# Column convolution regrouped by batch half, with new block layouts for its operands, PSUM tiles, host packing and unpacking

A Trainium2 kernel in Tile, reviewed for correctness before it was run.

## The reference

~~~python
import numpy as np
import jax
import jax.numpy as jnp
def _softmax(x, axis=-1):
    return jax.nn.softmax(x, axis=axis)
def _gelu(x):
    return jax.nn.gelu(x, approximate=True)
def _silu(x):
    return jax.nn.silu(x)
def _sigmoid(x):
    return jax.nn.sigmoid(x)
def _layernorm(x, axis=-1, eps=1e-5):
    m = jnp.mean(x, axis=axis, keepdims=True)
    v = jnp.var(x, axis=axis, keepdims=True)
    return (x - m) / jnp.sqrt(v + eps)
def _scatter_add(tgt, idx, src, axis=0):
    return tgt.at[idx].add(src)
def _segment_sum(src, seg, n):
    return jax.ops.segment_sum(src, seg, n)
kernel_name = 'mk_conv_seq_d2_conv_nhwc256_4ca787'
def setup_inputs(seed: int = 0):
    np.random.seed(seed)
    _w = jnp.asarray
    def _rec_inputs():
        import jax
        import jax.numpy as jnp
        _gk = jax.random.key(seed)
        x = -0.0003929 + 0.9999 * jax.random.normal(jax.random.fold_in(_gk, 1), (4, 64, 256, 256), jnp.float32)
        return x
    x = _rec_inputs()
    def _L0_conv_setup():
        import jax, jax.numpy as jnp
        import numpy as np
        import math
        B, D_MODEL, EMB, ORDER, SEQ = (4, 64, 33, 64, 256)
        TARGET, FAST_PCT, SLOW_PCT = (0.01, 0.3, 1.5)
        def _pos_emb(L, emb_dim):
            t = jnp.linspace(0.0, 1.0, L)[None, :, None]
            bands = (emb_dim - 1) // 2
            t_r = jnp.linspace(0.0, L - 1.0, L)[None, :, None]
            w = 2.0 * math.pi * t_r / L
            f = jnp.linspace(0.0001, bands - 1.0, bands)[None, None]
            zc = jnp.exp(-1j * f * w)
            z = jnp.concatenate([t, zc.real, zc.imag], axis=-1)
            return (z.astype(jnp.float32), t.astype(jnp.float32))
        def _implicit_filter(z, w1, b1, w2, b2, w3, b3, wo, freq, t, deltas):
            h = jnp.sin(freq * (z @ w1 + b1))
            h = jnp.sin(freq * (h @ w2 + b2))
            h = jnp.sin(freq * (h @ w3 + b3))
            h = h @ wo
            decay = jnp.exp(-t * jnp.abs(deltas))
            return h * decay
        key = jax.random.key(seed)
        ks = jax.random.split(key, 24)
        z, _ = _pos_emb(SEQ, EMB)
        def lin(k, fan_in, fan_out):
            return jax.random.normal(k, (fan_in, fan_out), jnp.float32) / np.sqrt(fan_in)
        inp = {'x': jax.random.normal(ks[0], (B, D_MODEL, SEQ, SEQ), jnp.float32), 'z': z, 'Xw1': lin(ks[1], EMB, ORDER), 'Xb1': jax.random.normal(ks[2], (ORDER,), jnp.float32) * 0.02, 'Xw2': lin(ks[3], ORDER, ORDER), 'Xb2': jax.random.normal(ks[4], (ORDER,), jnp.float32) * 0.02, 'Xw3': lin(ks[5], ORDER, ORDER), 'Xb3': jax.random.normal(ks[6], (ORDER,), jnp.float32) * 0.02, 'Xwo': lin(ks[7], ORDER, D_MODEL), 'Xfreq': jnp.ones((1, ORDER), jnp.float32), 'Yw1': lin(ks[8], EMB, ORDER), 'Yb1': jax.random.normal(ks[9], (ORDER,), jnp.float32) * 0.02, 'Yw2': lin(ks[10], ORDER, ORDER), 'Yb2': jax.random.normal(ks[11], (ORDER,), jnp.float32) * 0.02, 'Yw3': lin(ks[12], ORDER, ORDER), 'Yb3': jax.random.normal(ks[13], (ORDER,), jnp.float32) * 0.02, 'Ywo': lin(ks[14], ORDER, D_MODEL), 'Yfreq': jnp.ones((1, ORDER), jnp.float32), 'bias': jax.random.normal(ks[15], (D_MODEL,), jnp.float32), 'L': SEQ}
        return inp
    _L0_conv_all = _L0_conv_setup()
    _L0_conv_in = {k: v for k, v in _L0_conv_all.items() if k in ('z', 'Xw1', 'Xb1', 'Xw2', 'Xb2', 'Xw3', 'Xb3', 'Xwo', 'Xfreq', 'Yw1', 'Yb1', 'Yw2', 'Yb2', 'Yw3', 'Yb3', 'Ywo', 'Yfreq', 'bias', )}
    del _L0_conv_all
    def _L1_conv_setup():
        import jax, jax.numpy as jnp
        import numpy as np
        BN_EPS = 1e-05
        key = jax.random.key(seed)
        k1, k2 = jax.random.split(key)
        B, P, S, D = (8, 64, 256, 256)
        x = jax.random.normal(k1, (B, P, S, D), dtype=jnp.float32)
        std = np.sqrt(2.0 / (S * S)).astype(np.float32)
        weights = jax.random.normal(k2, (P, S, S), dtype=jnp.float32) * std
        gamma = jnp.ones((P,), dtype=jnp.float32)
        beta = jnp.zeros((P,), dtype=jnp.float32)
        return {'x': x, 'weights': weights, 'gamma': gamma, 'beta': beta}
    _L1_conv_all = _L1_conv_setup()
    _L1_conv_in = {k: v for k, v in _L1_conv_all.items() if k in ('weights', 'gamma', 'beta', )}
    del _L1_conv_all
    return {
        "x": x,
        "L0_conv_z": _L0_conv_in["z"],
        "L0_conv_Xw1": _L0_conv_in["Xw1"],
        "L0_conv_Xb1": _L0_conv_in["Xb1"],
        "L0_conv_Xw2": _L0_conv_in["Xw2"],
        "L0_conv_Xb2": _L0_conv_in["Xb2"],
        "L0_conv_Xw3": _L0_conv_in["Xw3"],
        "L0_conv_Xb3": _L0_conv_in["Xb3"],
        "L0_conv_Xwo": _L0_conv_in["Xwo"],
        "L0_conv_Xfreq": _L0_conv_in["Xfreq"],
        "L0_conv_Yw1": _L0_conv_in["Yw1"],
        "L0_conv_Yb1": _L0_conv_in["Yb1"],
        "L0_conv_Yw2": _L0_conv_in["Yw2"],
        "L0_conv_Yb2": _L0_conv_in["Yb2"],
        "L0_conv_Yw3": _L0_conv_in["Yw3"],
        "L0_conv_Yb3": _L0_conv_in["Yb3"],
        "L0_conv_Ywo": _L0_conv_in["Ywo"],
        "L0_conv_Yfreq": _L0_conv_in["Yfreq"],
        "L0_conv_bias": _L0_conv_in["bias"],
        "L1_conv_weights": _L1_conv_in["weights"],
        "L1_conv_gamma": _L1_conv_in["gamma"],
        "L1_conv_beta": _L1_conv_in["beta"],
    }
def reference(x, L0_conv_z, L0_conv_Xw1, L0_conv_Xb1, L0_conv_Xw2, L0_conv_Xb2, L0_conv_Xw3, L0_conv_Xb3, L0_conv_Xwo, L0_conv_Xfreq, L0_conv_Yw1, L0_conv_Yb1, L0_conv_Yw2, L0_conv_Yb2, L0_conv_Yw3, L0_conv_Yb3, L0_conv_Ywo, L0_conv_Yfreq, L0_conv_bias, L1_conv_weights, L1_conv_gamma, L1_conv_beta):
    import jax
    import jax.numpy as jnp
    def _L0_conv_ref(x, z, Xw1, Xb1, Xw2, Xb2, Xw3, Xb3, Xwo, Xfreq, Yw1, Yb1, Yw2, Yb2, Yw3, Yb3, Ywo, Yfreq, bias, L):
        import jax, jax.numpy as jnp
        import numpy as np
        import math
        B, D_MODEL, EMB, ORDER, SEQ = (4, 64, 33, 64, 256)
        TARGET, FAST_PCT, SLOW_PCT = (0.01, 0.3, 1.5)
        def _pos_emb(L, emb_dim):
            t = jnp.linspace(0.0, 1.0, L)[None, :, None]
            bands = (emb_dim - 1) // 2
            t_r = jnp.linspace(0.0, L - 1.0, L)[None, :, None]
            w = 2.0 * math.pi * t_r / L
            f = jnp.linspace(0.0001, bands - 1.0, bands)[None, None]
            zc = jnp.exp(-1j * f * w)
            z = jnp.concatenate([t, zc.real, zc.imag], axis=-1)
            return (z.astype(jnp.float32), t.astype(jnp.float32))
        def _implicit_filter(z, w1, b1, w2, b2, w3, b3, wo, freq, t, deltas):
            h = jnp.sin(freq * (z @ w1 + b1))
            h = jnp.sin(freq * (h @ w2 + b2))
            h = jnp.sin(freq * (h @ w3 + b3))
            h = h @ wo
            decay = jnp.exp(-t * jnp.abs(deltas))
            return h * decay
        d_model = x.shape[1]
        t = jnp.linspace(0.0, 1.0, L)[None, :, None].astype(jnp.float32)
        max_dec = math.log(TARGET) / FAST_PCT
        min_dec = math.log(TARGET) / SLOW_PCT
        deltas = jnp.linspace(min_dec, max_dec, d_model)[None, None].astype(jnp.float32)
        hx = _implicit_filter(z, Xw1, Xb1, Xw2, Xb2, Xw3, Xb3, Xwo, Xfreq, t, deltas)
        hy = _implicit_filter(z, Yw1, Yb1, Yw2, Yb2, Yw3, Yb3, Ywo, Yfreq, t, deltas)
        k = jnp.einsum('ijk,imk->ijmk', hx, hy)[0]
        k = jnp.transpose(k, (2, 0, 1))
        fft_size = 2 * L
        k_f = jnp.fft.rfft2(k, s=(fft_size, fft_size)) / fft_size
        u_f = jnp.fft.rfft2(x.astype(jnp.float32), s=(fft_size, fft_size))
        y = jnp.fft.irfft2(u_f * k_f, s=(fft_size, fft_size))[..., :L, :L]
        out = y + x * bias[:, None, None]
        return out.astype(x.dtype)
    def _L1_conv_ref(x, weights, gamma, beta):
        import jax, jax.numpy as jnp
        import numpy as np
        BN_EPS = 1e-05
        D = x.shape[-1]
        inv_dim = 1.0 / jnp.sqrt(jnp.asarray(D, dtype=x.dtype))
        scores = jnp.einsum('bpsd,bptd->bpst', x, x) * inv_dim
        red = jnp.sum(scores * weights[None], axis=-1, keepdims=True)
        y = x + red
        mean = jnp.mean(y, axis=(0, 2, 3), keepdims=True)
        var = jnp.var(y, axis=(0, 2, 3), keepdims=True)
        y_hat = (y - mean) * jax.lax.rsqrt(var + BN_EPS)
        return y_hat * gamma[None, :, None, None] + beta[None, :, None, None]
    def _gn(v, G=32, eps=1e-5):
        B_, H_, W_, C_ = v.shape
        g = v.reshape(B_, H_, W_, G, C_ // G)
        m = jnp.mean(g, axis=(1, 2, 4), keepdims=True)
        s = jnp.var(g, axis=(1, 2, 4), keepdims=True)
        return ((g - m) / jnp.sqrt(s + eps)).reshape(v.shape)
    def _ln_c(v, eps=1e-6):
        m = jnp.mean(v, axis=-1, keepdims=True)
        s = jnp.var(v, axis=-1, keepdims=True)
        return (v - m) / jnp.sqrt(s + eps)
    def _ln_t(v, eps=1e-5):
        m = jnp.mean(v, axis=-1, keepdims=True)
        s = jnp.var(v, axis=-1, keepdims=True)
        return (v - m) / jnp.sqrt(s + eps)
    def _to_tokens(v):
        B_, H_, W_, C_ = v.shape
        return v.reshape(B_, H_ * W_, C_)
    def _from_tokens(t, like):
        return t.reshape(like.shape)
    x = _L0_conv_ref(x, L0_conv_z, L0_conv_Xw1, L0_conv_Xb1, L0_conv_Xw2, L0_conv_Xb2, L0_conv_Xw3, L0_conv_Xb3, L0_conv_Xwo, L0_conv_Xfreq, L0_conv_Yw1, L0_conv_Yb1, L0_conv_Yw2, L0_conv_Yb2, L0_conv_Yw3, L0_conv_Yb3, L0_conv_Ywo, L0_conv_Yfreq, L0_conv_bias, 256)
    x = _L1_conv_ref(x, L1_conv_weights, L1_conv_gamma, L1_conv_beta)
    return x
_drawn_inputs = setup_inputs
def setup_inputs(seed=0):
    import zlib
    import numpy as np
    out = dict(_drawn_inputs(seed))
    spreads = {'L0_conv_Xfreq': (1.0, 0.6),
     'L0_conv_Yfreq': (1.0, 0.6),
     'L1_conv_gamma': (1.0, 0.2),
     'L1_conv_beta': (0.0, 0.1)}
    factors = {'L0_conv_Xb1': 8.0,
     'L0_conv_Xb2': 8.0,
     'L0_conv_Xb3': 8.0,
     'L0_conv_Yb1': 8.0,
     'L0_conv_Yb2': 8.0,
     'L0_conv_Yb3': 8.0}
    for name, (base, spread) in spreads.items():
        noise = np.random.default_rng([zlib.crc32(name.encode()), seed]).standard_normal(out[name].shape)
        drawn = base * np.exp(spread * noise) if base else spread * noise
        out[name] = jnp.asarray(drawn.astype(out[name].dtype))
    for name, factor in factors.items():
        out[name] = (out[name] * factor).astype(out[name].dtype)
    return out
~~~

## The kernel before

This version failed with a data race:

~~~text
PsumBankConflict: PSUM bank conflict (core 0): PE WRITE(p2_0_0_208) and the earlier PE WRITE(p2_0_0_208) both use PSUM bank 2, partitions 64-95, and nothing orders them: the earlier instruction is PE instruction #31 and engine PE is only synchronized with PE instructions through #20. PSUM collision: two Tensor Engine matmuls from different row tiles (stationary operands at SBUF partitions 0 and 64, tiling mode 64x64) write the same PSUM bank quadrant (partitions 64-127 and 64-127) without ordering. The PE array runs different row tiles of one tiling mode concurrently; on trn2 this is NRT error 1004 (PSUM_COLLISION) at 4 or more fp32 columns per matmul and silently wrong sums at 1-2 columns. Order the two with a semaphore wait, or put them on different banks. (neuron-cc's scheduler fences such pairs, in a pass concourse does not run; Tile serializes the accesses to each PSUM bank.)
Prior Instruction I-222 :  PE Matmult out=[dt.float32@p2_0_0_208_set+33024:[[512, 64], [1, 256]]] in=[dt.float32@z_0_169_set+1024:[[2048, 64], [1, 256]], dt.float32@toep_0_150_set+320:[[512, 64], [1, 64]]] start_tensor_calc=False stop_tensor_calc=False tile_size=(64, 64) tile_position=(0, 64) 
Current Instruction I-236 :  PE Matmult out=[dt.float32@p2_0_0_208_set+32768:[[512, 64], [1, 256]]] in=[dt.float32@z_0_169_set+131072:[[2048, 64], [1, 256]], dt.float32@toep_0_150_set+33024:[[512, 64], [1, 64]]] start_tensor_calc=False stop_tensor_calc=False tile_size=(64, 64) tile_position=(64, 64) 
~~~

~~~python
import math
from contextlib import ExitStack
import concourse.bass as bass
import concourse.tile as tile
from concourse import bass_isa, mybir
from concourse._compat import with_exitstack
F32 = mybir.dt.float32
AF = mybir.ActivationFunctionType
ALU = mybir.AluOpType
RED = bass_isa.ReduceOp
PSUM = bass.MemoryType.PSUM
DRAM = bass.MemoryType.DRAM
B, C, S = 4, 64, 256
P = 128
EMB = 33
FFT = 2 * S
GW = S + P
H = P // 2
RS, CS = (0, 1, 0, 1), (0, 0, 1, 1)
BN_EPS = 1e-5
PI2_A = 6.28125
PI2_B = 0.0019340515136718750
PI2_C = 2.0 * math.pi - PI2_A - PI2_B
ROUND = 1.5 * 2.0**23
PI_IN = 3.1415925
@with_exitstack
def conv_scores_bn_kernel(
    ctx: ExitStack,
    tc: tile.TileContext,
    x: bass.AP,
    xT: bass.AP,
    wl: bass.AP,
    zT: bass.AP,
    fw: bass.AP,
    fb: bass.AP,
    decay: bass.AP,
    chan: bass.AP,
    eye: bass.AP,
    out: bass.AP,
):
    nc = tc.nc
    const = ctx.enter_context(tc.tile_pool(name="const", bufs=1))
    dram = ctx.enter_context(tc.tile_pool(name="dram", bufs=1, space=DRAM))
    ld = ctx.enter_context(tc.tile_pool(name="ld", bufs=3))
    wk = ctx.enter_context(tc.tile_pool(name="wk", bufs=2))
    sm = ctx.enter_context(tc.tile_pool(name="sm", bufs=3))
    xs, xts, ws, hs = {}, {}, {}, {}
    def load_x(c):
        xin = ld.tile([P, 2, B, S], F32, tag="xin", name=f"xin_{c}")
        nc.sync.dma_start(xin, x[c])
        xs[c] = xin
    def load_xt(c):
        xt = ld.tile([P, 2, B, S], F32, tag="xt", name=f"xt_{c}")
        nc.sync.dma_start(xt, xT[c])
        xts[c] = xt
    def load_w(c):
        w = ld.tile([P, 4, P], F32, tag="w", name=f"w_{c}")
        nc.sync.dma_start(w, wl[c])
        ws[c] = w
    zT_sb = const.tile([EMB, S], F32, name="zT_sb")
    nc.sync.dma_start(zT_sb, zT)
    fw_sb = const.tile([P, 4, P], F32, name="fw_sb")
    nc.scalar.dma_start(fw_sb, fw)
    fb_sb = const.tile([P, 4], F32, name="fb_sb")
    nc.sync.dma_start(fb_sb, fb)
    decay_sb = const.tile([P, S], F32, name="decay_sb")
    nc.scalar.dma_start(decay_sb, decay)
    chan_sb = const.tile([P, 3, C], F32, name="chan_sb")
    nc.scalar.dma_start(chan_sb.rearrange("p a c -> p (a c)"), chan.to_broadcast([P, 3 * C]))
    eye_sb = const.tile([P, P], F32, name="eye_sb")
    nc.scalar.dma_start(eye_sb, eye)
    eps = const.tile([P, 1], F32, name="eps")
    nc.vector.memset(eps, BN_EPS)
    gam = const.tile([P, C], F32, name="gam")
    nc.vector.tensor_scalar(gam, chan_sb[:, 1, :], -0.5, None, ALU.mult)
    g_sb = const.tile([P, GW], F32, name="g_sb")
    nc.vector.memset(g_sb[:, :P], 0.0)
    load_x(0)
    load_xt(0)
    load_w(0)
    g_dram = dram.tile([P, GW], F32, name="g_dram")
    with tc.tile_pool(name="fps", bufs=2, space=PSUM) as fps:
        rhs = zT_sb
        for layer in range(3):
            K = rhs.shape[0]
            ph = fps.tile([P, S], F32, tag="ph", name=f"ph_{layer}")
            nc.tensor.matmul(ph, lhsT=fw_sb[:K, layer, :], rhs=rhs, start=True, stop=True)
            a = wk.tile([P, S], F32, tag="fa", name=f"fa_{layer}")
            nc.vector.tensor_scalar(
                a, ph, fb_sb[:, layer : layer + 1], fb_sb[:, 3:4], ALU.add, ALU.mult
            )
            k = wk.tile([P, S], F32, tag="fk", name=f"fk_{layer}")
            nc.vector.tensor_scalar(k, a, 1.0 / (2.0 * math.pi), ROUND, ALU.mult, ALU.add)
            nc.vector.tensor_scalar(k, k, ROUND, None, ALU.subtract)
            for part in (PI2_A, PI2_B, PI2_C):
                nc.vector.scalar_tensor_tensor(a, k, -part, a, ALU.mult, ALU.add)
            nc.vector.tensor_scalar(a, a, PI_IN, -PI_IN, ALU.min, ALU.max)
            h = wk.tile([P, S], F32, tag="fh", name=f"fh_{layer}")
            nc.scalar.activation(h, a, AF.Sin)
            rhs = h
        ph = fps.tile([P, S], F32, tag="ph", name="ph_out")
        nc.tensor.matmul(ph, lhsT=fw_sb[:, 3, :], rhs=rhs, start=True, stop=True)
        nc.vector.tensor_tensor(g_sb[:, P:], ph, decay_sb, ALU.mult)
        nc.sync.dma_start(g_dram, g_sb)
    def load_h(c):
        toep = ld.tile([P, 2, S], F32, tag="toep", name=f"toep_{c}")
        row = g_dram.offset + c * GW
        nc.sync.dma_start(
            toep[:, 0, :], bass.AP(g_dram.tensor, row + 1, [[1, P], [1, S]])
        )
        row += C * GW
        nc.sync.dma_start(
            toep[:, 1, :], bass.AP(g_dram.tensor, row + 1 + H, [[0, 2], [1, H], [1, S]])
        )
        hs[c] = toep
    ps1 = ctx.enter_context(tc.tile_pool(name="ps1", bufs=2, space=PSUM))
    ps2 = ctx.enter_context(tc.tile_pool(name="ps2", bufs=4, space=PSUM))
    psg = ctx.enter_context(tc.tile_pool(name="psg", bufs=2, space=PSUM))
    st8 = {}
    def conv_rows(c, z, bs):
        xin, toep = xs[c], hs[c]
        for b in bs:
            p1 = ps1.tile([P, 2, S], F32, tag="p1", name=f"p1_{c}_{b}")
            for m in range(2):
                cols = bass.ts(m, P)
                nc.tensor.matmul(
                    p1[:, m, :], lhsT=xin[:, 0, b, cols], rhs=toep[:, 0, :],
                    start=True, stop=False,
                )
                nc.tensor.matmul(
                    p1[:, m, P:], lhsT=xin[:, 1, b, cols], rhs=toep[:, 0, :P],
                    start=False, stop=True,
                )
            nc.scalar.copy(z[:, :, b, :], p1)
    even = [((0, 0), (1, 0)), ((2, 0), (3, 0)), ((2, 2), (3, 2))]
    steps = []
    for u in (0, 2):
        for pair in even:
            steps.append([(u + v, ij) for ij in pair for v in range(2)])
    for u, w in (
        ((0, (1, 1)), (0, (2, 1))),
        ((0, (3, 1)), (2, (1, 1))),
        ((0, (3, 3)), (2, (3, 1))),
        ((2, (3, 3)), (2, (2, 1))),
    ):
        steps.append([(b + v, ij) for b, ij in (u, w) for v in range(2)])
    order = [t for step in steps for t in step]
    first, last = {}, {}
    for n, (b, (i, _)) in enumerate(order):
        first.setdefault((b, i % 2), n)
        last[(b, i % 2)] = n
    def conv_cols(c, z):
        xt, toep, x0 = xts.pop(c), hs.pop(c), st8[c][0]
        xs.pop(c)
        p2 = [ps2.tile([P, 2, S], F32, tag="p2", name=f"p2_{c}_{b}") for b in range(B)]
        for n, (b, (i, j)) in enumerate(order):
            ri = bass.ts((j + RS[b]) % 2, H)
            ro = bass.ts((i + CS[b]) % 2, H)
            nc.tensor.matmul(
                p2[b][ro, i // 2, :],
                lhsT=toep[ri, 1, bass.ts(i - j, H)], rhs=z[ri, j // 2, b, :],
                start=(first[(b, i % 2)] == n), stop=(last[(b, i % 2)] == n),
                skip_group_check=True,
            )
        for b in range(B):
            nc.vector.scalar_tensor_tensor(
                x0[:, :, b, :], xt[:, :, b, :], chan_sb[:, 0, c : c + 1], p2[b],
                ALU.mult, ALU.add,
            )
    def begin(c):
        x0 = wk.tile([P, 2, B, S], F32, tag="x0", name=f"x0_{c}", bufs=3)
        red0 = sm.tile([P, B], F32, tag="red0", name=f"red0_{c}")
        sp = wk.tile([P, B, 2, P], F32, tag="sp", name=f"sp_{c}")
        pr = wk.tile([P, B, 2, P], F32, tag="pr", name=f"pr_{c}")
        rd = wk.tile([P, B, S], F32, tag="rd", name=f"rd_{c}")
        st8[c] = (x0, red0, sp, pr, rd)
    def gram(c, b):
        x0, red0, _, pr, _ = st8[c]
        w = ws[c]
        g = psg.tile([P, 3, P], F32, tag="g", name=f"g_{c}_{b}")
        for k in range(2):
            nc.tensor.matmul(
                g[:, 0:2, :], lhsT=x0[:, k, b, :P], rhs=x0[:, k, b, :],
                start=(k == 0), stop=(k == 1),
            )
        for k in range(2):
            nc.tensor.matmul(
                g[:, 2, :], lhsT=x0[:, k, b, P:], rhs=x0[:, k, b, P:],
                start=(k == 0), stop=(k == 1),
            )
        junk = wk.tile([P, 2, P], F32, tag="junk", name=f"junk_{c}_{b}")
        nc.vector.scalar_tensor_tensor(
            junk, g[:, 0:2, :], 1.0 / math.sqrt(S), w[:, 0:2, :],
            ALU.mult, ALU.mult, accum_out=red0[:, b : b + 1],
        )
        nc.vector.scalar_tensor_tensor(
            pr[:, b], g[:, 1:3, :], 1.0 / math.sqrt(S), w[:, 2:4, :], ALU.mult, ALU.mult
        )
    def spread(c, b):
        _, red0, sp, _, _ = st8[c]
        nc.scalar.activation(sp[:, b, 0, :], eye_sb, AF.Identity, scale=red0[:, b : b + 1])
    def all_sum(c):
        _, _, sp, pr, rd = st8[c]
        nc.vector.tensor_tensor(sp[:, :, 1, :], pr[:, :, 0, :], pr[:, :, 1, :], ALU.add)
        nc.gpsimd.partition_all_reduce(
            rd.rearrange("p b s -> p (b s)"), sp.rearrange("p b k s -> p (b k s)"), P, RED.add
        )
    def add_red(c, m):
        x0, _, _, _, rd = st8[c]
        nc.vector.tensor_tensor(x0[:, m], x0[:, m], rd, ALU.add)
    def part_stats(c):
        x0 = st8[c][0]
        bst = sm.tile([P, 4, 6], F32, tag="bst", name=f"bst_{c}")
        for m in range(2):
            for h in range(2):
                nc.vector.bn_stats(bst[:, 2 * m + h, :], x0[:, m, 2 * h : 2 * h + 2, :])
        return bst
    def stats(c, bst):
        mv = sm.tile([P, 3], F32, tag="mv", name=f"mv_{c}")
        nc.vector.bn_aggr(mv[:, 0:2], bst.rearrange("p n s -> p (n s)"))
        tot = sm.tile([P, 2], F32, tag="tot", name=f"tot_{c}")
        nc.gpsimd.partition_all_reduce(tot[:, 0:1], mv[:, 0:1], P, RED.add)
        return mv, tot
    def stats2(c, mv, tot):
        d = sm.tile([P, 2], F32, tag="d", name=f"d_{c}")
        nc.scalar.activation(d[:, 0:1], tot[:, 0:1], AF.Identity, scale=-1.0 / P)
        nc.scalar.activation(d[:, 1:2], mv[:, 0:1], AF.Identity, bias=d[:, 0:1])
        nc.scalar.activation(mv[:, 2:3], d[:, 1:2], AF.Identity, scale=d[:, 1:2], bias=mv[:, 1:2])
        nc.gpsimd.partition_all_reduce(tot[:, 1:2], mv[:, 2:3], P, RED.add)
        return d
    def root(c, tot):
        r = sm.tile([P, 1], F32, tag="r", name=f"r_{c}")
        nc.scalar.activation(r, tot[:, 1:2], AF.Sqrt, bias=eps, scale=1.0 / P)
        v = sm.tile([P, 1], F32, tag="v", name=f"v_{c}")
        nc.scalar.activation(v, tot[:, 1:2], AF.Identity, bias=eps, scale=1.0 / P)
        return v, r
    def scale_shift(c, d, v, r):
        nc.vector.reciprocal(r, r)
        u = sm.tile([P, 1], F32, tag="u", name=f"u_{c}")
        nc.vector.tensor_scalar(u, v, r, r, ALU.mult, ALU.mult)
        nc.vector.tensor_scalar(u, u, -3.0, r, ALU.add, ALU.mult)
        g = sm.tile([P, 1], F32, tag="g", name=f"g_{c}")
        nc.vector.tensor_tensor(g, u, gam[:, c : c + 1], ALU.mult)
        sh = sm.tile([P, 1], F32, tag="sh", name=f"sh_{c}")
        nc.vector.scalar_tensor_tensor(
            sh, g, d[:, 0:1], chan_sb[:, 2, c : c + 1], ALU.mult, ALU.add
        )
        return g, sh
    def finish(c, g, sh, m, o):
        nc.scalar.activation(o[:, m], st8[c][0][:, m], AF.Identity, bias=sh, scale=g)
        nc.scalar.dma_start(out[c, :, m], o[:, m])
    load_h(0)
    load_x(1)
    load_h(1)
    load_xt(1)
    load_w(1)
    load_x(2)
    load_h(2)
    ctx.enter_context(tc.manual_schedule())
    zs = {}
    def begin_rows(c):
        zs[c] = wk.tile([P, 2, B, S], F32, tag="z", name=f"z_{c}")
    begin_rows(0)
    conv_rows(0, zs[0], range(B))
    for c in range(C + 2):
        p, q = c - 1, c - 2
        if c + 2 < C:
            load_w(c + 2)
            load_xt(c + 2)
        if c + 3 < C:
            load_x(c + 3)
            load_h(c + 3)
        if 0 <= p < C:
            spread(p, 3)
            all_sum(p)
        if q >= 0:
            mv, tot = stats(q, part_stats(q))
        if c < C:
            begin(c)
            conv_cols(c, zs.pop(c))
        if c + 1 < C:
            begin_rows(c + 1)
            conv_rows(c + 1, zs[c + 1], (0, 1, 2))
        if q >= 0:
            d = stats2(q, mv, tot)
        if c + 1 < C:
            conv_rows(c + 1, zs[c + 1], (3,))
        if 0 <= p < C:
            add_red(p, 0)
            add_red(p, 1)
        if q >= 0:
            v, r = root(q, tot)
            g, sh = scale_shift(q, d, v, r)
            o = wk.tile([P, 2, B, S], F32, tag="o", name=f"o_{q}")
            finish(q, g, sh, 0, o)
            finish(q, g, sh, 1, o)
            del st8[q], ws[q]
        if c < C:
            for b in range(B):
                gram(c, b)
                if b < B - 1:
                    spread(c, b)
def kernel(**inputs):
    import numpy as np
    import concourse.bacc as bacc
    from concourse.bass_utils import run_bass_kernel_spmd
    a = {k: np.asarray(v) for k, v in inputs.items()}
    t = np.linspace(0.0, 1.0, S).astype(np.float32)
    low, high = math.log(0.01) / 1.5, math.log(0.01) / 0.3
    deltas = np.abs(np.linspace(low, high, C)).astype(np.float32)
    dec = np.exp(-(deltas[:, None] * t[None])).astype(np.float32)
    decay = np.concatenate([dec, dec / np.float32(FFT)], 0)
    fw = np.zeros((P, 4, P), np.float32)
    fb = np.zeros((P, 4), np.float32)
    for i, n in enumerate("XY"):
        lo, hi = i * C, (i + 1) * C
        fw[:EMB, 0, lo:hi] = a[f"L0_conv_{n}w1"]
        fw[lo:hi, 1, lo:hi] = a[f"L0_conv_{n}w2"]
        fw[lo:hi, 2, lo:hi] = a[f"L0_conv_{n}w3"]
        fw[lo:hi, 3, lo:hi] = a[f"L0_conv_{n}wo"]
        for j, b in enumerate(("b1", "b2", "b3")):
            fb[lo:hi, j] = a[f"L0_conv_{n}{b}"]
        fb[lo:hi, 3] = a[f"L0_conv_{n}freq"][0]
    xb = a["x"].reshape(B, C, 2, P, 2, 2, H)
    xi = xb[:, :, :, ::-1, :, :, ::-1]
    xi = np.stack([np.roll(xi[b], RS[b], 4) for b in range(B)])
    xo = np.stack([np.roll(xb[b], CS[b], 4) for b in range(B)])
    w = a["L1_conv_weights"].reshape(C, 2, P, 2, P)
    wl = np.stack(
        [w[:, 0, :, 0], w[:, 0, :, 1], w[:, 1, :, 0].swapaxes(1, 2), w[:, 1, :, 1].swapaxes(1, 2)],
        2,
    )
    arrays = {
        "x": xi.transpose(1, 3, 2, 0, 4, 5, 6).reshape(C, P, 2, B, S),
        "xT": xo.transpose(1, 5, 6, 4, 0, 2, 3).reshape(C, P, 2, B, S),
        "wl": wl,
        "zT": a["L0_conv_z"][0].T,
        "fw": fw,
        "fb": fb,
        "decay": decay,
        "chan": np.concatenate(
            [a["L0_conv_bias"], a["L1_conv_gamma"], a["L1_conv_beta"]]
        )[None],
        "eye": np.eye(P, dtype=np.float32),
    }
    arrays = {f"in_{k}": np.ascontiguousarray(v) for k, v in arrays.items()}
    nc = bacc.Bacc("TRN2", target_bir_lowering=False, num_devices=1)
    args = [
        nc.dram_tensor(k, v.shape, mybir.dt.from_np(v.dtype), kind="ExternalInput").ap()
        for k, v in arrays.items()
    ]
    o = nc.dram_tensor("out", (C, P, 2, B, S), F32, kind="ExternalOutput").ap()
    with tile.TileContext(nc) as tc:
        conv_scores_bn_kernel(tc, *args, o)
    r = run_bass_kernel_spmd(nc, [arrays], core_ids=[0])
    y = r.results[0]["out"].reshape(C, 2, H, 2, B, S)
    y = y.transpose(4, 0, 5, 3, 1, 2)
    y = np.stack([np.roll(y[b], CS[b], 3) for b in range(B)])
    return np.ascontiguousarray(y.reshape(B, C, S, S))
~~~

## The change

The change reorganises the column pass of the separable convolution so that each PSUM bank belongs to one PE row tile. Batches are split as b = 2u + v. The v half picks the 64 partitions of the stationary and moving operands, and the u pair rides in a 512-column moving operand. Output column blocks are paired by `BLK` so that both PE column tiles carry five block products each, and the bias term for a finished pair of banks is added while the other pair is still accumulating. The host packing, the `xin` and `z` tiles and the final unpacking follow the new block order.

~~~diff
--- before.py
+++ after.py
@@ -15,9 +15,9 @@
 EMB = 33
 FFT = 2 * S
 GW = S + P
 H = P // 2
-RS, CS = (0, 1, 0, 1), (0, 0, 1, 1)
+BLK = ((0, 1), (3, 2))
 BN_EPS = 1e-5
 PI2_A = 6.28125
 PI2_B = 0.0019340515136718750
 PI2_C = 2.0 * math.pi - PI2_A - PI2_B
@@ -45,9 +45,9 @@
     wk = ctx.enter_context(tc.tile_pool(name="wk", bufs=2))
     sm = ctx.enter_context(tc.tile_pool(name="sm", bufs=3))
     xs, xts, ws, hs = {}, {}, {}, {}
     def load_x(c):
-        xin = ld.tile([P, 2, B, S], F32, tag="xin", name=f"xin_{c}")
+        xin = ld.tile([P, 2, 2, 4, P], F32, tag="xin", name=f"xin_{c}")
         nc.sync.dma_start(xin, x[c])
         xs[c] = xin
     def load_xt(c):
         xt = ld.tile([P, 2, B, S], F32, tag="xt", name=f"xt_{c}")
@@ -115,59 +115,55 @@
         hs[c] = toep
     ps1 = ctx.enter_context(tc.tile_pool(name="ps1", bufs=2, space=PSUM))
     ps2 = ctx.enter_context(tc.tile_pool(name="ps2", bufs=4, space=PSUM))
     psg = ctx.enter_context(tc.tile_pool(name="psg", bufs=2, space=PSUM))
-    st8 = {}
-    def conv_rows(c, z, bs):
-        xin, toep = xs[c], hs[c]
-        for b in bs:
-            p1 = ps1.tile([P, 2, S], F32, tag="p1", name=f"p1_{c}_{b}")
-            for m in range(2):
-                cols = bass.ts(m, P)
-                nc.tensor.matmul(
-                    p1[:, m, :], lhsT=xin[:, 0, b, cols], rhs=toep[:, 0, :],
-                    start=True, stop=False,
-                )
-                nc.tensor.matmul(
-                    p1[:, m, P:], lhsT=xin[:, 1, b, cols], rhs=toep[:, 0, :P],
-                    start=False, stop=True,
-                )
-            nc.scalar.copy(z[:, :, b, :], p1)
-    even = [((0, 0), (1, 0)), ((2, 0), (3, 0)), ((2, 2), (3, 2))]
-    steps = []
-    for u in (0, 2):
-        for pair in even:
-            steps.append([(u + v, ij) for ij in pair for v in range(2)])
-    for u, w in (
-        ((0, (1, 1)), (0, (2, 1))),
-        ((0, (3, 1)), (2, (1, 1))),
-        ((0, (3, 3)), (2, (3, 1))),
-        ((2, (3, 3)), (2, (2, 1))),
-    ):
-        steps.append([(b + v, ij) for b, ij in (u, w) for v in range(2)])
-    order = [t for step in steps for t in step]
-    first, last = {}, {}
-    for n, (b, (i, _)) in enumerate(order):
-        first.setdefault((b, i % 2), n)
-        last[(b, i % 2)] = n
+    st8, zs = {}, {}
+    def conv_rows(c, t):
+        xin, toep, z = xs[c], hs[c], zs[c]
+        u, js = t // 2, 2 * (t % 2)
+        p1 = ps1.tile([P, 2, S], F32, tag="p1", name=f"p1_{c}_{t}")
+        for j in range(2):
+            nc.tensor.matmul(
+                p1[:, j, :], lhsT=xin[:, 0, u, js + j, :], rhs=toep[:, 0, :],
+                start=True, stop=False,
+            )
+            nc.tensor.matmul(
+                p1[:, j, P:], lhsT=xin[:, 1, u, js + j, :], rhs=toep[:, 0, :P],
+                start=False, stop=True,
+            )
+        nc.scalar.copy(z[:, js : js + 2, u, :], p1)
+    quarters = [
+        [(BLK[mo][h], j, mo, h) for mo in range(2) for j in range(BLK[mo][h] + 1)]
+        for h in range(2)
+    ]
     def conv_cols(c, z):
         xt, toep, x0 = xts.pop(c), hs.pop(c), st8[c][0]
         xs.pop(c)
-        p2 = [ps2.tile([P, 2, S], F32, tag="p2", name=f"p2_{c}_{b}") for b in range(B)]
-        for n, (b, (i, j)) in enumerate(order):
-            ri = bass.ts((j + RS[b]) % 2, H)
-            ro = bass.ts((i + CS[b]) % 2, H)
-            nc.tensor.matmul(
-                p2[b][ro, i // 2, :],
-                lhsT=toep[ri, 1, bass.ts(i - j, H)], rhs=z[ri, j // 2, b, :],
-                start=(first[(b, i % 2)] == n), stop=(last[(b, i % 2)] == n),
-                skip_group_check=True,
-            )
-        for b in range(B):
-            nc.vector.scalar_tensor_tensor(
-                x0[:, :, b, :], xt[:, :, b, :], chan_sb[:, 0, c : c + 1], p2[b],
-                ALU.mult, ALU.add,
-            )
+        xv = x0.rearrange("p m (u v) s -> p m v u s", v=2)
+        xtv = xt.rearrange("p m (u v) s -> p m v u s", v=2)
+        p2 = {
+            (mo, v): ps2.tile([P, 2, S], F32, tag="p2", name=f"p2_{c}_{mo}_{v}")
+            for mo in range(2) for v in range(2)
+        }
+        done = 0
+        for n in range(len(quarters[0])):
+            for h in range(2):
+                i, j, mo, _ = quarters[h][n]
+                for v in range(2):
+                    rows = bass.ts(v, H)
+                    nc.tensor.matmul(
+                        p2[mo, v][bass.ts(h, H)],
+                        lhsT=toep[rows, 1, bass.ts(i - j, H)], rhs=z[rows, j, :, :],
+                        start=(j == 0), stop=(j == i),
+                    )
+            rest = {q[2] for h in range(2) for q in quarters[h][n + 1 :]}
+            while done < 2 and done not in rest:
+                for v in range(2):
+                    nc.vector.scalar_tensor_tensor(
+                        xv[:, done, v], xtv[:, done, v], chan_sb[:, 0, c : c + 1], p2[done, v],
+                        ALU.mult, ALU.add,
+                    )
+                done += 1
     def begin(c):
         x0 = wk.tile([P, 2, B, S], F32, tag="x0", name=f"x0_{c}", bufs=3)
         red0 = sm.tile([P, B], F32, tag="red0", name=f"red0_{c}")
         sp = wk.tile([P, B, 2, P], F32, tag="sp", name=f"sp_{c}")
@@ -256,13 +252,13 @@
     load_w(1)
     load_x(2)
     load_h(2)
     ctx.enter_context(tc.manual_schedule())
-    zs = {}
     def begin_rows(c):
-        zs[c] = wk.tile([P, 2, B, S], F32, tag="z", name=f"z_{c}")
+        zs[c] = wk.tile([P, 4, 2, S], F32, tag="z", name=f"z_{c}")
     begin_rows(0)
-    conv_rows(0, zs[0], range(B))
+    for t in range(4):
+        conv_rows(0, t)
     for c in range(C + 2):
         p, q = c - 1, c - 2
         if c + 2 < C:
             load_w(c + 2)
@@ -279,13 +275,14 @@
             begin(c)
             conv_cols(c, zs.pop(c))
         if c + 1 < C:
             begin_rows(c + 1)
-            conv_rows(c + 1, zs[c + 1], (0, 1, 2))
+            for t in range(3):
+                conv_rows(c + 1, t)
         if q >= 0:
             d = stats2(q, mv, tot)
         if c + 1 < C:
-            conv_rows(c + 1, zs[c + 1], (3,))
+            conv_rows(c + 1, 3)
         if 0 <= p < C:
             add_red(p, 0)
             add_red(p, 1)
         if q >= 0:
@@ -320,20 +317,19 @@
         fw[lo:hi, 3, lo:hi] = a[f"L0_conv_{n}wo"]
         for j, b in enumerate(("b1", "b2", "b3")):
             fb[lo:hi, j] = a[f"L0_conv_{n}{b}"]
         fb[lo:hi, 3] = a[f"L0_conv_{n}freq"][0]
-    xb = a["x"].reshape(B, C, 2, P, 2, 2, H)
-    xi = xb[:, :, :, ::-1, :, :, ::-1]
-    xi = np.stack([np.roll(xi[b], RS[b], 4) for b in range(B)])
-    xo = np.stack([np.roll(xb[b], CS[b], 4) for b in range(B)])
+    xi = a["x"].reshape(2, 2, C, 2, P, 4, H)[:, :, :, :, ::-1, :, ::-1]
+    blk = np.array(BLK).T.reshape(-1)
+    xo = a["x"].reshape(B, C, S, 4, H)[:, :, :, blk].reshape(B, C, S, 2, 2, H)
     w = a["L1_conv_weights"].reshape(C, 2, P, 2, P)
     wl = np.stack(
         [w[:, 0, :, 0], w[:, 0, :, 1], w[:, 1, :, 0].swapaxes(1, 2), w[:, 1, :, 1].swapaxes(1, 2)],
         2,
     )
     arrays = {
-        "x": xi.transpose(1, 3, 2, 0, 4, 5, 6).reshape(C, P, 2, B, S),
-        "xT": xo.transpose(1, 5, 6, 4, 0, 2, 3).reshape(C, P, 2, B, S),
+        "x": xi.transpose(2, 4, 3, 0, 5, 1, 6).reshape(C, P, 2, 2, 4, P),
+        "xT": xo.transpose(1, 3, 5, 4, 0, 2).reshape(C, P, 2, B, S),
         "wl": wl,
         "zT": a["L0_conv_z"][0].T,
         "fw": fw,
         "fb": fb,
@@ -353,7 +349,7 @@
     with tile.TileContext(nc) as tc:
         conv_scores_bn_kernel(tc, *args, o)
     r = run_bass_kernel_spmd(nc, [arrays], core_ids=[0])
     y = r.results[0]["out"].reshape(C, 2, H, 2, B, S)
-    y = y.transpose(4, 0, 5, 3, 1, 2)
-    y = np.stack([np.roll(y[b], CS[b], 3) for b in range(B)])
+    y = y.transpose(4, 0, 5, 1, 3, 2).reshape(B, C, S, 4, H)
+    y = y[:, :, :, np.argsort(blk)]
     return np.ascontiguousarray(y.reshape(B, C, S, S))
~~~

## The check

The check is the build for the chip, then a run in the instruction-level simulator with its race detector on. The run must end, and the outputs must be finite and agree with the reference within bounds. The ways it can end:

A. it passes
B. a data race: two accesses to the same memory (SBUF, PSUM or DRAM) that nothing orders, a PSUM bank conflict among them
C. a semaphore race: a wait that different increments can meet, or an increment or clear that is not ordered with a wait and can change what the wait sees
D. deadlock or hang: instructions wait on each other for ever, whether the build finds the cycle, the simulator stops, or the run times out
E. NaN or inf turns up in an output or on the way
F. wrong values: finite, but they differ from the reference by more than the check allows
G. a read of memory that was never written or still holds another tile's data, or an access out of bounds
H. the build refuses the kernel: no space, an operand or instruction that the hardware rules do not allow, or a check of the builder such as low-precision accumulation
I. the chip stops the program with an error

## The review, before the run

**PSUM banks in `conv_cols` (highest risk).** The earlier version let stationary operands at partitions 0 and 64 write one bank quadrant. Now the operands use `rows = bass.ts(v, H)` and the output is `p2[mo, v][bass.ts(h, H)]`. Bank (mo, v) is therefore written only by row tile v, and h selects disjoint partition halves, which are different column tiles. The two row tiles always land in different banks.

When a bank passes to the next channel, a DVE read of the old tile lies between the two PE writers. That read waits for the PE, and the new writer waits for that read. This holds whichever slot is handed out.

**Accumulation flags.** `quarters[0]` is (0,0), (3,0), (3,1), (3,2), (3,3). `quarters[1]` is (1,0), (1,1), (2,0), (2,1), (2,2). Both lists have five entries.

Each (mo, h) group runs j = 0..i, with `start=(j == 0)` and `stop=(j == i)`. In bank (1, v) the h=0 group opens at n=1 and the h=1 group opens at n=2, so both are open at once. They occupy partitions 0–63 and 64–127. The Trainium skill's PSUM page says that a start clears bits per bank and written 32-partition quadrant, so neither disturbs the other.

`skip_group_check=True` is gone. A checker that looked at banks alone would object to these open groups. This is the place that deserves the least trust.

**Early evacuation.** At n=0, `rest` is {0, 1}. At n=1 it is {1}, so the mo=0 banks are read after (1,1), their last matmul. At n=4 it is empty and mo=1 follows. The DVE reads banks (0, v) while the PE writes banks (1, v).

**PSUM space.** 2 (`ps1`) + 4 (`ps2`) + 2 (`psg`) = 8 banks. A p2 tile is 2×256 fp32, exactly one bank, and N=512 is legal.

**Row pass.** The host transpose gives `xin` as [row, k, u, column block, v·64 + reversed column]. For t = 0..3, (u, js) is (0,0), (0,2), (1,0), (1,2), so `z[:, js : js + 2, u, :]` fills all of [P, 4, 2, S]. The second j's start clears bits over the j=0 columns, but that half has already finished accumulating.

**Column pass values.** `toep[p, 1, s]` is hy[s − (63 − p)], and z partition p holds column 63 − p. The slice `bass.ts(i - j, H)` therefore gives hy[(i−j)·64 + o − col]. The largest table index is 65 + 63 + 255 = 383, inside `GW` = 384.

**Layouts of x0 and xt.** `xv[:, done, v]` has axes (u, s) and matches p2. `blk` is [0, 3, 1, 2] in (h, mo) order, the same order as the reshape of `xo`. The output transpose yields (B, C, S, h, mo, o), and `np.argsort(blk)` = [0, 2, 3, 1] restores natural blocks. The Gram product sums over all columns, so a common permutation does not affect it.

**Slots and order.** `z` has two slots, and z_{c+1} needs only `conv_cols(c-1)` finished. `load_h(c + 3)` waits for `conv_cols(c)`, which comes later in the code. Those matmuls need nothing queued behind that DMA, so there is no cycle, and that part is unchanged. x0_{c+3} follows `finish(c)`. Tile sizes are unchanged, and SBUF use is about 160 KiB per partition.

**Semaphores.** There are no hand-written waits, so all of them are generated.

**Operand rules.** The bias addition has one PSUM input and two SBUF operands starting at partition 0. All matmul shapes agree: [64,64] and [64,2,256] into [64,2,256].

**Uninitialised reads.** Both p2 halves, all of `z` and all of `x0` are written before they are read.

**Unchanged tail.** The symmetric use of `g[:, 1:3, :]` against transposed weights is right. So are the identity-diagonal all-reduce, the variance from per-partition means, and the Newton step with −0.5·gamma. The 1/512 factor sits in `decay`. The earlier failure came before most of this ran, so it is verified only by reading. Everything is fp32.

Chances: A 0.80, B 0.05, C 0.01, D 0.03, E 0.01, F 0.04, G 0.01, H 0.04, I 0.01.

Forecast: A

## The result

The version passed the check. It also gave the right result on a Trainium2 chip.

## Why

**One PE row tile per bank.** In the earlier version the operands sat at `ri = bass.ts((j + RS[b]) % 2, H)` and the output in `p2[b]`. As j advanced, one accumulation group moved between row tiles 0 and 64 while it stayed in one bank and partition half. The tool message names exactly that: `tile_position=(0, 64)` and `tile_position=(64, 64)` both writing `p2_0_0_208`, with nothing ordering them.

The new code stores the four column blocks along the free axis, so j is picked by `rhs=z[rows, j, :, :]` and no longer moves the partitions. `rows = bass.ts(v, H)` fixes the row tile, and v is also part of the bank key `p2[mo, v]`. Two row tiles therefore never share a live p2 bank. Keying the bank by mo and u, or adding both v products into one half, would have brought the conflict back (not run).

**Two column tiles in one bank.** h = 0 and h = 1 write `p2[mo, v][bass.ts(h, H)]`, which are partitions 0–63 and 64–127. Both groups of a mo=1 bank are open together. The Trainium skill's page "PSUM — Partial Sum Buffer" gives a start's effect as one bank over the quadrants it writes, and lets different column tiles use disjoint partitions of a bank. So `start=(j == 0)` of one half leaves the other half's sum alone. The check accepted this without `skip_group_check=True`.

**Bank handed to the next channel.** A bank's next owner may use the other row tile. The `scalar_tensor_tensor` on `p2[done, v]` stands between the two owners: it waits for the old matmuls, and the new matmul waits for it.

**Early evacuation.** `rest` lists the mo values that still have products to come. It is {0, 1} at n=0, {1} at n=1, and empty at n=4. Banks (0, v) are read after product (1,1), and banks (1, v) after (3,3) and (2,2). Reading (0, v) at n=0 would have been ordered but would have come while the h=1 half held only a partial sum (not run).

**The pairing in `BLK`.** `((0, 1), (3, 2))` gives 1+4 and 2+3 products, five on each side, and the loop runs `len(quarters[0])` trips. With `((0, 1), (2, 3))` the lists would hold 4 and 6. The loop would stop before products (3,2) and (3,3), `rest` would never lose 1, and the m=1 half of `x0` would never be written (not run).

**Block order on the host.** `blk` is [0, 3, 1, 2] in (h, mo) order. It orders `xo`, and therefore the bias term, in the same way as the partitions and m axis of `x0`. `np.argsort(blk)` = [0, 2, 3, 1] undoes it. Using `blk` again would have permuted output blocks 1, 2 and 3 (not run). The scores sum over all columns and the statistics over all elements, so both ignore the permutation.

**What is not settled.** The pass covers all these points at once, and no run isolates one. The earlier failure confirms only the row-tile conflict. Acceptance of the open groups does not show whether the group check counts partitions or works in some other way. Neither run says anything about speed.

## On a chip

The Trainium skill's PSUM page says that a read close to a collision can return wrong data even without an error, so a race-free simulation leaves real engine timing open, along with the PSUM bits left by an earlier kernel. The code meets the first with generated waits on each bank, separate banks per row tile and reads of banks that the PE is not writing, and the second with a start on every group. The result reports correct output on a Trainium2 chip, but nothing shown says how many runs were made or which kernels came before.

## The review in hindsight

The forecast was right. The deciding step was "Bank (mo, v) is therefore written only by row tile v, and h selects disjoint partition halves", because it answers the conflict in the tool message directly. The review then closed the case of a bank passing between channels with the DVE read in between.

It gave least trust to the open groups left after `skip_group_check=True` was removed. The check accepted them, as the per-quadrant rule would lead one to expect. The counts of five products per side and the `rest` values at n=0, 1 and 4 were worked out and agree with the code.

One step was loose: "`toep[p, 1, s]` is hy[s − (63 − p)]" is stated for every p, yet it holds only with p counted inside each 64-partition half. The pattern `[[0, 2], [1, H], [1, S]]` in `load_h` repeats the same rows for both halves, and the reversal of the last H axis in `xi` matches it. That line should have been cited, since the v = 1 row tile depends on it. The conclusion does not change.

## What to carry to other kernels

When small matmuls are packed into PE row tiles, list for every PSUM bank which stationary start partitions write it; one index should fix both the row tile and the bank. Put the contraction blocks on the free axis if a group would otherwise move between row tiles. When work is split into lists that advance together, count their lengths and check that every bank is evacuated only after its last product. When blocks are permuted, follow one permutation through packing, the bias operand and unpacking.
